# Two-layer graph network: weighted scatter-add, then tensor-product message passing, each normalised

A Trainium2 kernel in raw Bass, and a series of changes to it. Each change is traced through the code, then its result is given.

Five engine programs run under one Block and are ordered only by semaphores; the 200,704 padded edges are taken as 392 superblocks of 512, in 49 turns of 8. Layer 0 gathers rows of `x`, scales them by edge weight, merges duplicate keys with a matmul against the equality matrix `same`, and scatter-adds the result into four DRAM tables, which are then summed and normalised. During that sweep the edge scalars are also split into three bf16 parts through `es_f`, `es_r` and `es_b` and stored to `es_split`, which feeds the small network of layer 1. Most stage semaphores are primed by 6 and raised once per superblock, so `after(s)` = s + 7 means that superblock `s` has passed the stage. The code also holds a windowed path, `program(True)`, for targets that lie within 128 rows of their superblock's first one; `both` emits `program(False)` only.

## The inputs

The reference program's inputs, by name, type and shape:

~~~text
x: float32 [12500, 32]
src: int32 [200000]
dst: int32 [200000]
edge_attr_4: float32 [200000, 4]
edge_attr_8: float32 [200000, 8]
edge_weight: float32 [200000]
L1_gnn_fc_w1: float32 [8, 256]
L1_gnn_fc_w2: float32 [256, 256]
~~~

## The kernel

This version passes the check below.

~~~python
from contextlib import ExitStack
import concourse.bass as bass
from concourse import mybir
F32 = mybir.dt.float32
BF16 = mybir.dt.bfloat16
I32 = mybir.dt.int32
ALU = mybir.AluOpType
ACT = mybir.ActivationFunctionType
AX_X = mybir.AxisListType.X
P = 128
N, E, D = 12500, 200000, 32
MUL, BASIS, HID = 8, 8, 256
T = 4
SB = P * T
U = 8
TURNS = -(-E // (SB * U))
NSB = TURNS * U
EP = NSB * SB
NJ = -(-N // P)
NP = P * NJ
ROWS = NP + P
WIN = P
SLOTS = 4
RING = 8
PRIME = 6
EPS = 1e-5
ESCOLS = 8 * EP // P
ESPART = ESCOLS // TURNS
NSPLIT = 3
KROWS = NSPLIT * NSPLIT * BASIS
CHUNK = 4
def after(s):
    return s + (1 + PRIME)
def spread(ap, axis, count):
    ap = ap.unsqueeze(axis)
    shape = list(ap.shape)
    shape[axis] = count
    return ap.to_broadcast(shape)
def gnn_kernel(nc, x, src, dst, first, weight, sh, es, w1, w2, out):
    tables = [nc.dram_tensor(f"table{t}", [ROWS, D], F32, kind="Internal").ap() for t in range(T)]
    nodes1 = nc.dram_tensor("nodes1", [NP, D], F32, kind="Internal").ap()
    es_split = nc.dram_tensor("es_split", [NSPLIT * BASIS, EP], BF16, kind="Internal").ap()
    ctx = ExitStack()
    with ctx:
        def sb(name, shape, dt=F32):
            return ctx.enter_context(nc.sbuf_tensor(name, shape, dt))
        def sem(name):
            return ctx.enter_context(nc.semaphore(name))
        src_i = sb("src_i", [P, NSB * T], I32)
        dst_i = sb("dst_i", [P, NSB * T], I32)
        first_i = sb("first_i", [P, NSB], I32)
        rel = sb("rel", [P, NSB * T])
        nrel = sb("nrel", [P, NSB * T])
        wgt = sb("wgt", [P, NSB * T])
        sh_sb = sb("sh_sb", [P, NSB * T * 4])
        big = sb("big", [P, ROWS])
        x1 = sb("x1", [P, NJ * D])
        work = sb("work", [P, NJ * D])
        stat = sb("stat", [P, 4, NJ])
        iota_sb = sb("iota_sb", [P, P])
        tri = sb("tri", [P, P])
        ident = sb("ident", [P, P])
        identb = sb("identb", [P, P], BF16)
        onescol = sb("onescol", [P, 1])
        zeros = sb("zeros", [P, ROWS // P * D // 3])
        trash = sb("trash", [P, 1])
        eps = sb("eps", [P, 1])
        ext = sb("ext", [P, 8])
        flag_i = sb("flag_i", [1, 1], I32)
        w1s = sb("w1s", [KROWS, 6, HID])
        w1p = sb("w1p", [KROWS, NSPLIT, HID], BF16)
        w1m = sb("w1m", [KROWS, NSPLIT])
        w1k = sb("w1k", [KROWS, HID], BF16)
        w2s = sb("w2s", [P, 2, HID])
        keyf = sb("keyf", [P, 2, T])
        oh_b = sb("oh_b", [P, 2, T, WIN], BF16)
        oht = sb("oht", [P, 2, T, P])
        oh = sb("oh", [P, 2, T, WIN])
        same = sb("same", [P, SLOTS, T, P])
        sq = sb("sq", [P, T, WIN])
        junk = sb("junk", [P, T, P])
        dup = sb("dup", [P, 2, 3, T])
        xwin = sb("xwin", [P, SLOTS, D])
        msg = sb("msg", [P, 2, T, D])
        comb = sb("comb", [P, RING, T, D])
        sidx = sb("sidx", [P, RING, T], I32)
        gidx = sb("gidx", [P, SLOTS, T], I32)
        gat = sb("gat", [P, SLOTS, T, D])
        hs = sb("hs", [KROWS, 2, CHUNK * SB], BF16)
        hT = sb("hT", [P, 2, 2, SB])
        vv = sb("vv", [P, T, MUL, 3])
        vdot = sb("vdot", [P, T, MUL])
        prod_s = sb("prod_s", [P, T, MUL, 2 * MUL])
        prod_v = sb("prod_v", [P, T, 4, MUL, MUL])
        red = sb("red", [P, T, 9, MUL])
        es_sb = sb("es_sb", [P, 2 * ESPART])
        es_b = [sb(f"es_b{m}", [P, ESPART], BF16) for m in range(NSPLIT)]
        ps_w = ctx.enter_context(nc.psum_tensor("ps_w", [P, 4, 512], F32))
        ps_h = ctx.enter_context(nc.psum_tensor("ps_h", [P, 2, 512], F32))
        ps_d = ctx.enter_context(nc.psum_tensor("ps_d", [P, 512], F32))
        ps_a = ctx.enter_context(nc.psum_tensor("ps_a", [P, 512], F32))
        es_f = es_sb[:, 0:ESPART]
        es_r = es_sb[:, ESPART:2 * ESPART]
        iota_ps = ps_d[:, 0:P]
        oht_ps = ps_w[:, 0, 0:SB // 2].bitcast(BF16).rearrange("p (t e) -> p t e", t=T)
        x_ps = ps_w[:, 1, 0:T * D].rearrange("p (t f) -> p t f", t=T)
        key_ps0 = ps_w[:, 2, :].rearrange("p (t e) -> p t e", t=T)
        comb_ps0 = ps_w[:, 3, 0:T * D].rearrange("p (t f) -> p t f", t=T)
        key_ps1 = ps_a[:, :].rearrange("p (t e) -> p t e", t=T)
        comb_ps1 = ps_a[:, 0:T * D].rearrange("p (t f) -> p t f", t=T)
        s_edges, s_w, s_sh, s_wload, s_init = map(sem, ("s_edges", "s_w", "s_sh", "s_wload", "s_init"))
        s_const, s_iotab, s_zero, s_step, s_flag, s_flagps = map(
            sem, ("s_const", "s_iotab", "s_zero", "s_step", "s_flag", "s_flagps"))
        s_nrel, s_esdone = sem("s_nrel"), sem("s_esdone")
        s_w1k, s_w2, s_link, s_ext = sem("s_w1k"), sem("s_w2"), sem("s_link"), sem("s_ext")
        s_es, s_esa, s_esb, s_esr, s_esc, s_esout = map(
            sem, ("s_es", "s_esa", "s_esb", "s_esr", "s_esc", "s_esout"))
        s_tab = sem("s_tab")
        s_x1out, s_out = sem("s_x1out"), sem("s_out")
        s_turned, s_turned_read = sem("s_turned"), sem("s_turned_read")
        s_landed = [sem(f"s_landed{n}") for n in range(2)]
        s_centred = [sem(f"s_centred{n}") for n in range(2)]
        s_squared = [sem(f"s_squared{n}") for n in range(2)]
        s_summed = [sem(f"s_summed{n}") for n in range(2)]
        s_std = [sem(f"s_std{n}") for n in range(2)]
        s_normed = [sem(f"s_normed{n}") for n in range(2)]
        def layer_sems(n):
            return {name: sem(f"{name}{n}") for name in (
                "keyf", "oh", "oht_ps", "oht", "key_ps", "same", "key_free", "sidx", "x_ps",
                "msg", "comb_ps", "comb", "retired", "gidx", "hps0", "hps1", "ht0", "ht1",
                "w_ps", "w_free", "pre", "dot", "ps", "pv", "rs", "rv", "scaled",
                "cross", "outer", "sq", "asked", "acc", "added")}
        L = [layer_sems(0), layer_sems(1)]
        s_xwin = [sem(f"s_xwin{q}") for q in range(SLOTS)]
        s_gat = [[sem(f"s_gat{n}_{q}") for q in range(SLOTS)] for n in range(2)]
        s_scat = [[sem(f"s_scat{n}_{t}") for t in range(T)] for n in range(2)]
        s_hs = [sem(f"s_hs{b}") for b in range(2)]
        block = ctx.enter_context(nc.Block())
        def sweep(eng, step, head=0):
            for i in range(head):
                for k in range(U):
                    step(i * U + k, k, i, lambda d: True)
            with eng.Fori(head, TURNS - 1) as i:
                for k in range(U):
                    step(i * U + k, k, i, lambda d: True)
            for k in range(U):
                step((TURNS - 1) * U + k, k, TURNS - 1, lambda d: k + d < U)
        def uses(i, k):
            return i * (U // SLOTS) + k // SLOTS
        def both(eng, program):
            eng.wait_ge(s_flag, 1)
            flag = eng.value_load(flag_i[0:1, 0:1], min_val=0, max_val=1)
            program(False)
        @block.sync
        def _(eng):
            eng.dma_start(dst_i[:, :], dst).then_inc(s_edges, 16)
            eng.dma_start(first_i[:, :], first).then_inc(s_edges, 16)
            eng.dma_start(src_i[:, :], src).then_inc(s_edges, 16)
            eng.dma_start(wgt[:, :], weight).then_inc(s_w, 16)
            for q in range(NSPLIT * NSPLIT):
                eng.dma_start(w1s[q * BASIS:(q + 1) * BASIS, 0, :], w1).then_inc(s_wload, 16)
            eng.dma_start(w2s[:, :, :], w2.rearrange("(c p) n -> p c n", c=2)).then_inc(s_wload, 16)
            eng.dma_start(sh_sb[:, :], sh).then_inc(s_sh, 16)
            eng.dma_start(tables[0].rearrange("(p r) f -> p (r f)", p=P),
                          x.rearrange("(p r) f -> p (r f)", p=P)).then_inc(s_init, 16)
            eng.wait_ge(s_zero, 1)
            for t in range(1, T):
                eng.dma_start(tables[t].rearrange("(p a r) f -> p a (r f)", p=P, a=3),
                                      spread(zeros[:, :], 1, 3)).then_inc(s_init, 16)
            es_out = es_split.rearrange("(m r) (c n) -> m (r c) n", m=NSPLIT, c=P // BASIS)
            es_in = es.rearrange("r (c n) -> (r c) n", c=P // BASIS)
            def split_io(k, i):
                if k == 0:
                    eng.wait_ge(s_esdone, i * 2 + 1)
                    eng.dma_start(es_f, es_in[:, bass.ds(i * ESPART, ESPART)]).then_inc(s_es, 16)
                if k == U - 1:
                    eng.wait_ge(s_esc, i + 1)
                    eng.sem_inc(s_esdone, 1)
                    for m in range(NSPLIT):
                        eng.dma_start(es_out[m, :, bass.ds(i * ESPART, ESPART)], es_b[m][:, :]).then_inc(s_esout, 16)
                    eng.wait_ge(s_esout, i * (16 * NSPLIT) + 16 * NSPLIT)
                    eng.sem_inc(s_esdone, 1)
            def load_tables():
                for t in range(T):
                    eng.dma_start(big[:, t * NJ * D:(t + 1) * NJ * D],
                                  tables[t][0:NP, :].rearrange("(p r) f -> p (r f)", p=P)).then_inc(s_tab, 16)
            def program(fast):
                def window(s, k, i, more):
                    if fast:
                        base = eng.value_load(first_i[0:1, bass.ds(s, 1)], min_val=0, max_val=N - 1)
                        eng.wait_ge(L[0]["x_ps"], after(s - SLOTS))
                        eng.dma_start(xwin[:, k % SLOTS, :], x[bass.ds(base, WIN), :]).then_inc(s_xwin[k % SLOTS], 16)
                    split_io(k, i)
                eng.wait_ge(s_edges, 48)
                eng.sem_inc(s_esdone, 1)
                sweep(eng, window)
                eng.wait_ge(s_landed[0], 1)
                load_tables()
                eng.wait_ge(s_normed[0], 1)
                eng.dma_start(nodes1.rearrange("(p r) f -> p (r f)", p=P), x1[:, :]).then_inc(s_x1out, 16)
                if not fast:
                    eng.wait_ge(s_tab, 16 * T)
                    for t in range(T):
                        eng.dma_start(tables[t].rearrange("(p a r) f -> p a (r f)", p=P, a=3),
                                      spread(zeros[:, :], 1, 3)).then_inc(s_init, 16)
                def scalars(s, k, i, more):
                    if k % CHUNK:
                        return
                    eng.wait_ge(L[1]["hps1"], after(s - CHUNK - 1))
                    b = k // CHUNK
                    for m in range(NSPLIT):
                        eng.dma_start(hs[m * NSPLIT * BASIS:(m + 1) * NSPLIT * BASIS, b, :],
                                      es_split[:, bass.ds(s * SB, CHUNK * SB)]).then_inc(s_hs[b], 16)
                sweep(eng, scalars)
                if not fast:
                    eng.wait_ge(s_landed[1], 1)
                    load_tables()
                eng.wait_ge(s_normed[1], 1)
                eng.dma_start(out.rearrange("(p r) f -> p (r f)", p=P), work[:, :]).then_inc(s_out, 16)
                eng.wait_ge(s_x1out, 16)
                eng.wait_ge(s_out, 16)
            both(eng, program)
        @block.gpsimd
        def _(eng):
            nc.gpsimd.memset(zeros[:, :], 0.0).then_inc(s_zero, 1)
            nc.gpsimd.iota(iota_sb[:, :], pattern=[[1, P]], base=0, channel_multiplier=0,
                           allow_small_or_imprecise_dtypes=True).then_inc(s_const, 1)
            nc.gpsimd.iota(trash[:, :], pattern=[[0, 1]], base=NP, channel_multiplier=1,
                           allow_small_or_imprecise_dtypes=True).then_inc(s_const, 1)
            nc.gpsimd.memset(eps[:, :], EPS).then_inc(s_const, 1)
            nc.gpsimd.memset(onescol[:, :], 1.0).then_inc(s_const, 1)
            nc.gpsimd.memset(tri[:, :], 1.0).then_inc(s_const, 1)
            nc.gpsimd.memset(ident[:, :], 0.0).then_inc(s_const, 1)
            nc.gpsimd.memset(identb[:, :], 0.0).then_inc(s_const, 1)
            nc.gpsimd.memset(w1m[:, :], 1.0).then_inc(s_const, 1)
            eng.wait_ge(s_const, 8)
            nc.gpsimd.affine_select(out=tri[:, :], in_=tri[:, :], compare_op=ALU.is_gt, fill=0.0,
                                    base=0, pattern=[[-1, P]], channel_multiplier=1).then_inc(s_const, 1)
            for m in (ident, identb):
                nc.gpsimd.affine_select(out=m[:, :], in_=m[:, :], compare_op=ALU.not_equal, fill=1.0,
                                        base=0, pattern=[[-1, P]], channel_multiplier=1).then_inc(s_const, 1)
            nc.gpsimd.affine_select(out=w1m[:, :], in_=w1m[:, :], compare_op=ALU.is_ge, fill=0.0,
                                    base=0, pattern=[[-NSPLIT * BASIS, NSPLIT]],
                                    channel_multiplier=1).then_inc(s_const, 1)
            eng.wait_ge(s_const, 12)
            nc.gpsimd.affine_select(out=w1m[:, :], in_=w1m[:, :], compare_op=ALU.is_ge, fill=0.0,
                                    base=NSPLIT * BASIS - 1, pattern=[[NSPLIT * BASIS, NSPLIT]],
                                    channel_multiplier=-1).then_inc(s_const, 1)
            def gather(n, s, k, i, table):
                q = k % SLOTS
                eng.wait_ge(L[n]["gidx"], after(s))
                eng.wait_ge(L[n]["msg" if n == 0 else "pv"], after(s - SLOTS))
                eng.sem_inc(L[n]["asked"], 1)
                for t in range(T):
                    nc.gpsimd.indirect_dma_start(
                        out=gat[:, q, t, :], out_offset=None, in_=table,
                        in_offset=bass.IndirectOffsetOnAxis(ap=gidx[:, q, t:t + 1], axis=0),
                    ).then_inc(s_gat[n][q], 16)
            def first_one(s):
                return isinstance(s, int) and s == 0
            def scatter(n, s, k, head):
                q = k % RING
                eng.wait_ge(L[n]["comb"], after(s))
                eng.wait_ge(L[n]["sidx"], after(s))
                for t in range(T):
                    if head:
                        eng.wait_ge(s_init, 16 * T * (n + 1))
                    else:
                        eng.wait_ge(s_scat[n][t], s * 16)
                    eng.sem_inc(L[n]["retired"], 1)
                    nc.gpsimd.indirect_dma_start(
                        out=tables[t], out_offset=bass.IndirectOffsetOnAxis(ap=sidx[:, q, t:t + 1], axis=0),
                        in_=comb[:, q, t, :], in_offset=None, compute_op=ALU.add,
                    ).then_inc(s_scat[n][t], 16)
            def program(fast):
                eng.sem_inc(L[0]["retired"], (RING - 1) * T)
                if fast:
                    sweep(eng, lambda s, k, i, more: scatter(0, s, k, first_one(s)), head=1)
                else:
                    for k in range(2):
                        gather(0, k, k, 0, x)
                    def step(s, k, i, more):
                        if more(2):
                            gather(0, s + 2, k + 2, i, x)
                        scatter(0, s, k, first_one(s))
                    sweep(eng, step, head=1)
                for t in range(T):
                    eng.wait_ge(s_scat[0][t], NSB * 16)
                eng.sem_inc(s_landed[0], 1)
                eng.wait_ge(s_x1out, 16)
                if fast:
                    sweep(eng, lambda s, k, i, more: gather(1, s, k, i, nodes1))
                else:
                    eng.sem_inc(L[1]["retired"], (RING - 1) * T)
                    for k in range(2):
                        gather(1, k, k, 0, nodes1)
                    def step(s, k, i, more):
                        if more(2):
                            gather(1, s + 2, k + 2, i, nodes1)
                        scatter(1, s, k, first_one(s))
                    sweep(eng, step, head=1)
                    for t in range(T):
                        eng.wait_ge(s_scat[1][t], NSB * 16)
                    eng.sem_inc(s_landed[1], 1)
            both(eng, program)
        @block.scalar
        def _(eng):
            eng.wait_ge(s_const, 13)
            nc.scalar.activation(iota_ps, iota_sb[:, :], ACT.Copy).then_inc(s_iotab, 1)
            def split(k, i):
                if k == 1:
                    eng.wait_ge(s_es, i * 16 + 16)
                    nc.scalar.activation(es_b[0][:, :], es_f, ACT.Copy).then_inc(s_esa, 1)
                if k == 3:
                    eng.wait_ge(s_esr, i + 1)
                    nc.scalar.activation(es_b[1][:, :], es_r, ACT.Copy).then_inc(s_esb, 1)
            def index(n, s, k, i, ids):
                eng.wait_ge(L[n]["msg" if n == 0 else "pv"], after(s - SLOTS))
                nc.scalar.activation(gidx[:, k % SLOTS, :], ids[:, bass.ds(s * T, T)], ACT.Copy)\
                    .then_inc(L[n]["gidx"], 1)
            def one_hot_out(s, k):
                eng.wait_ge(L[0]["oht_ps"], after(s))
                eng.wait_ge(L[0]["x_ps"], after(s - 2))
                nc.scalar.activation(oht[:, k % 2, :, :], oht_ps, ACT.Copy).then_inc(L[0]["oht"], 1)
            def comb_out(n, s, k):
                eng.wait_ge(L[n]["comb_ps"], after(s))
                eng.wait_ge(L[n]["retired"], s * T + T)
                nc.scalar.activation(comb[:, k % RING, :, :], comb_ps0 if n == 0 else comb_ps1, ACT.Copy)\
                    .then_inc(L[n]["comb"], 1)
            def hidden(s, k):
                for c in range(2):
                    eng.wait_ge(L[1][f"hps{c}"], after(s))
                    nc.scalar.activation(hT[:, k % 2, c, :], ps_h[:, c, :], ACT.Relu,
                                         scale=(2.0 / BASIS) ** 0.5).then_inc(L[1][f"ht{c}"], 1)
            def one_hot(s, k):
                eng.wait_ge(L[1]["oh"], after(s - 1))
                for t in range(T):
                    last = nc.scalar.activation(sq[:, t, :], iota_sb[:, :], ACT.Square,
                                                bias=nrel[:, bass.ds(s * T + t, 1)])
                last.then_inc(L[1]["sq"], 1)
                eng.wait_ge(L[1]["sq"], after(s))
                eng.wait_ge(L[1]["acc"], after(s - 2))
                nc.scalar.activation(oh[:, k % 2, :, :], sq[:, :, :], ACT.Relu, scale=-1.0, bias=onescol[:, :])\
                    .then_inc(L[1]["oh"], 1)
            def norm(n):
                eng.wait_ge(s_centred[n], 1)
                nc.scalar.activation(big[:, 0:NJ * D], work[:, :], ACT.Square).then_inc(s_squared[n], 1)
                eng.wait_ge(s_summed[n], 1)
                nc.scalar.activation(stat[:, 2, :], stat[:, 1, :], ACT.Sqrt, bias=eps[:, :],
                                     scale=1.0 / D).then_inc(s_std[n], 1)
            def program(fast):
                eng.sem_inc(L[0]["comb"], PRIME)
                eng.sem_inc(L[0]["oht"], PRIME)
                eng.sem_inc(L[0]["gidx"], PRIME)
                eng.sem_inc(L[1]["gidx"], PRIME)
                eng.wait_ge(s_nrel, 1)
                eng.sem_inc(L[1]["comb"], PRIME)
                eng.sem_inc(L[1]["ht0"], PRIME)
                eng.sem_inc(L[1]["ht1"], PRIME)
                eng.sem_inc(L[1]["sq"], PRIME)
                eng.sem_inc(L[1]["oh"], PRIME)
                eng.wait_ge(s_edges, 48)
                if fast:
                    one_hot_out(0, 0)
                    one_hot_out(1, 1)
                else:
                    for k in range(3):
                        index(0, k, k, 0, dst_i)
                def step0(s, k, i, more):
                    if not fast and more(3):
                        index(0, s + 3, k + 3, i, dst_i)
                    if fast and more(2):
                        one_hot_out(s + 2, k + 2)
                    comb_out(0, s, k)
                    split(k, i)
                sweep(eng, step0)
                norm(0)
                for k in range(3):
                    index(1, k, k, 0, src_i)
                for k in range(2):
                    hidden(k, k)
                def step1(s, k, i, more):
                    if more(3):
                        index(1, s + 3, k + 3, i, src_i)
                    if more(2):
                        hidden(s + 2, k + 2)
                    if fast:
                        one_hot(s, k)
                    if not fast:
                        comb_out(1, s, k)
                sweep(eng, step1)
                norm(1)
            both(eng, program)
        @block.tensor
        def _(eng):
            eng.wait_ge(s_const, 13)
            eng.wait_ge(s_step, 4)
            nc.tensor.matmul(ps_a[0:1, 0:1], ext[:, 4:5], onescol[:, :], start=True, stop=True).then_inc(s_flagps, 1)
            def one_hot_turn(s, k):
                eng.wait_ge(L[0]["oh"], after(s))
                eng.wait_ge(L[0]["oht"], after(s - 1))
                for t in range(T):
                    last = nc.tensor.transpose(oht_ps[:, t, :], oh_b[:, k % 2, t, :], identb[:, :])
                last.then_inc(L[0]["oht_ps"], 1)
            def keys(n, s, k):
                eng.wait_ge(L[n]["keyf"], after(s))
                eng.wait_ge(L[n]["key_free"], after(s - 1))
                if n == 1:
                    eng.wait_ge(L[1]["comb"], after(s - 1))
                for t in range(T):
                    last = nc.tensor.transpose((key_ps0 if n == 0 else key_ps1)[:, t, :],
                                               keyf[:, k % 2, t:t + 1].to_broadcast([P, P]), ident[:, :])
                last.then_inc(L[n]["key_ps"], 1)
            def pick(s, k, i):
                eng.wait_ge(L[0]["oht"], after(s))
                eng.wait_ge(s_xwin[k % SLOTS], uses(i, k) * 16 + 16)
                eng.wait_ge(L[0]["msg"], after(s - 1))
                for t in range(T):
                    last = nc.tensor.matmul(x_ps[:, t, :], oht[:, k % 2, t, :], xwin[:, k % SLOTS, :],
                                            start=True, stop=True)
                last.then_inc(L[0]["x_ps"], 1)
            def combine(n, s, k):
                eng.wait_ge(L[n]["msg"], after(s))
                eng.wait_ge(L[n]["same"], after(s))
                eng.wait_ge(L[n]["comb"], after(s - 1))
                if n == 1:
                    eng.wait_ge(L[1]["key_free"], after(s))
                for t in range(T):
                    last = nc.tensor.matmul((comb_ps0 if n == 0 else comb_ps1)[:, t, :],
                                            same[:, k % SLOTS, t, :], msg[:, k % 2, t, :], start=True, stop=True)
                last.then_inc(L[n]["comb_ps"], 1)
            def hidden(s, k, i):
                b = k // CHUNK % 2
                if k % CHUNK == 0:
                    eng.wait_ge(s_hs[b], (i + k // U) * (16 * NSPLIT) + 16 * NSPLIT)
                for c in range(2):
                    eng.wait_ge(L[1][f"ht{c}"], after(s - 1))
                    nc.tensor.matmul(ps_h[:, c, :], w1k[:, c * P:(c + 1) * P],
                                     hs[:, b, k % CHUNK * SB:(k % CHUNK + 1) * SB], start=True, stop=True)\
                        .then_inc(L[1][f"hps{c}"], 1)
            def weights(s, k):
                for c in range(2):
                    eng.wait_ge(L[1][f"ht{c}"], after(s))
                eng.wait_ge(L[1]["pv"], after(s - 2))
                for t in range(T):
                    at = 2 * (k % 2) + t // 2
                    for c in range(2):
                        last = nc.tensor.matmul(ps_w[:, at, t % 2 * HID:(t % 2 + 1) * HID],
                                                hT[:, k % 2, c, t * P:(t + 1) * P], w2s[:, c, :],
                                                start=(c == 0), stop=(c == 1))
                last.then_inc(L[1]["w_ps"], 1)
            def window_sum(s, k):
                eng.wait_ge(L[1]["msg"], after(s))
                eng.wait_ge(L[1]["oh"], after(s))
                eng.wait_ge(L[1]["added"], after(s - 1))
                for t in range(T):
                    last = nc.tensor.matmul(ps_a[0:D, 0:WIN], msg[:, k % 2, t, :], oh[:, k % 2, t, :],
                                            start=(t == 0), stop=(t == T - 1))
                last.then_inc(L[1]["acc"], 1)
            def program(fast):
                for name in ("oht_ps", "key_ps", "x_ps", "comb_ps"):
                    eng.sem_inc(L[0][name], PRIME)
                for name in ("hps0", "hps1", "w_ps", "acc", "key_ps", "comb_ps"):
                    eng.sem_inc(L[1][name], PRIME)
                for k in range(2):
                    if fast:
                        one_hot_turn(k, k)
                    keys(0, k, k)
                if fast:
                    pick(0, 0, 0)
                def step0(s, k, i, more):
                    if more(2):
                        keys(0, s + 2, k + 2)
                    if fast and more(1):
                        pick(s + 1, k + 1, i)
                    combine(0, s, k)
                    if fast and more(2):
                        one_hot_turn(s + 2, k + 2)
                sweep(eng, step0)
                eng.wait_ge(s_w1k, 1)
                eng.wait_ge(s_w2, 1)
                eng.wait_ge(s_normed[0], 1)
                hidden(0, 0, 0)
                hidden(1, 1, 0)
                weights(0, 0)
                def step1(s, k, i, more):
                    if more(2):
                        hidden(s + 2, k + 2, i)
                    if more(1):
                        weights(s + 1, k + 1)
                    if fast:
                        window_sum(s, k)
                    else:
                        keys(1, s, k)
                        combine(1, s, k)
                sweep(eng, step1)
                if fast:
                    eng.wait_ge(L[1]["added"], after(NSB - 1))
                    eng.wait_ge(L[1]["pv"], after(NSB - 1))
                    acc_v = big[0:D, 0:NP].rearrange("f (p j) -> f j p", j=NJ)
                    for j in range(NJ):
                        if j % 16 == 0 and j >= 64:
                            eng.wait_ge(s_turned_read, j // 16 - 3)
                        last = nc.tensor.transpose(ps_w[:, j // 16 % 4, j % 16 * D:(j % 16 + 1) * D],
                                                   acc_v[:, j, :], ident[0:D, 0:D])
                        if j % 16 == 15 or j == NJ - 1:
                            last.then_inc(s_turned, 1)
            both(eng, program)
        @block.vector
        def _(eng):
            V = nc.vector
            eng.wait_ge(s_edges, 48)
            rel_v = rel[:, :].rearrange("p (s t) -> p s t", t=T)
            V.tensor_tensor(rel_v, dst_i[:, :].rearrange("p (s t) -> p s t", t=T),
                            spread(first_i[:, :], 2, T), ALU.subtract).then_inc(s_step, 1)
            eng.wait_ge(s_step, 1)
            V.tensor_scalar(nrel[:, :], rel[:, :], -1.0, None, ALU.mult).then_inc(s_nrel, 1)
            V.tensor_reduce(ext[:, 0:1], rel[:, :], AX_X, ALU.max).then_inc(s_step, 1)
            V.tensor_reduce(ext[:, 1:2], rel[:, :], AX_X, ALU.min).then_inc(s_step, 1)
            eng.wait_ge(s_step, 3)
            V.tensor_scalar(ext[:, 2:3], ext[:, 0:1], WIN - 0.5, None, ALU.is_gt).then_inc(s_ext, 1)
            V.tensor_scalar(ext[:, 3:4], ext[:, 1:2], -0.5, None, ALU.is_lt).then_inc(s_ext, 1)
            eng.wait_ge(s_ext, 2)
            V.tensor_tensor(ext[:, 4:5], ext[:, 2:3], ext[:, 3:4], ALU.add).then_inc(s_step, 1)
            eng.wait_ge(s_flagps, 1)
            V.tensor_scalar(flag_i[:, :], ps_a[0:1, 0:1], 0.5, None, ALU.is_gt).then_inc(s_flag, 1)
            eng.wait_ge(s_wload, 16 * 10)
            eng.wait_ge(s_const, 13)
            w = lambda j: w1s[:, j, :]
            chain = [0]
            def link(ins):
                chain[0] += 1
                ins.then_inc(s_link, 1)
                eng.wait_ge(s_link, chain[0])
            link(V.tensor_copy(w1p[:, 0, :], w(0)))
            link(V.tensor_tensor(w(1), w(0), w1p[:, 0, :], ALU.subtract))
            link(V.tensor_copy(w1p[:, 1, :], w(1)))
            link(V.tensor_tensor(w(2), w(1), w1p[:, 1, :], ALU.subtract))
            link(V.tensor_copy(w1p[:, 2, :], w(2)))
            link(V.tensor_scalar(w(3), w1p[:, 0, :], w1m[:, 0:1], None, ALU.mult))
            link(V.scalar_tensor_tensor(w(4), w1p[:, 1, :], w1m[:, 1:2], w(3), ALU.mult, ALU.add))
            V.scalar_tensor_tensor(w1k[:, :], w1p[:, 2, :], w1m[:, 2:3], w(4), ALU.mult, ALU.add)\
                .then_inc(s_w1k, 1)
            scale = (1.0 / HID ** 0.5) * (1.0 / 128.0) ** 0.5 / (E / N) ** 0.5
            link(V.tensor_scalar(w2s[:, :, :], w2s[:, :, :], scale, None, ALU.mult))
            V.tensor_scalar(w2s[:, :, 2 * MUL * MUL:3 * MUL * MUL], w2s[:, :, 2 * MUL * MUL:3 * MUL * MUL],
                            1.0 / 3.0 ** 0.5, None, ALU.mult).then_inc(s_w2, 1)
            def split(k, i):
                if k == 2:
                    eng.wait_ge(s_esa, i + 1)
                    V.tensor_tensor(es_r, es_f, es_b[0][:, :], ALU.subtract).then_inc(s_esr, 1)
                if k == 4:
                    eng.wait_ge(s_esb, i + 1)
                    V.tensor_tensor(es_b[2][:, :], es_r, es_b[1][:, :], ALU.subtract).then_inc(s_esc, 1)
            def key_cast(n, s, k, ids):
                eng.wait_ge(L[n]["sidx"], after(s - 2))
                V.tensor_copy(keyf[:, k % 2, :], ids[:, bass.ds(s * T, T)]).then_inc(L[n]["keyf"], 1)
            def one_hot(s, k):
                eng.wait_ge(L[0]["oht_ps"], after(s - 2))
                V.tensor_tensor(oh_b[:, k % 2, :, :], spread(iota_ps, 1, T),
                                spread(rel[:, bass.ds(s * T, T)], 2, WIN), ALU.is_equal)\
                    .then_inc(L[0]["oh"], 1)
            def dedupe(n, s, k):
                b = k % 2
                key_ps = key_ps0 if n == 0 else key_ps1
                eng.wait_ge(L[n]["keyf"], after(s))
                eng.wait_ge(L[n]["key_ps"], after(s))
                eng.wait_ge(L[n]["comb"], after(s - SLOTS))
                V.tensor_tensor(same[:, k % SLOTS, :, :], key_ps, spread(keyf[:, b, :], 2, P), ALU.is_equal)\
                    .then_inc(L[n]["same"], 1)
                for t in range(T):
                    last = V.scalar_tensor_tensor(junk[:, t, :], key_ps[:, t, :], keyf[:, b, t:t + 1], tri[:, :],
                                                  ALU.is_equal, ALU.mult, accum_out=dup[:, b, 0, t:t + 1])
                last.then_inc(L[n]["key_free"], 1)
                V.tensor_scalar(dup[:, b, 1, :], keyf[:, b, :], -1.0, trash[:, :], ALU.mult, ALU.add)\
                    .then_inc(L[n]["scaled"], 1)
                eng.wait_ge(L[n]["key_free"], after(s))
                eng.wait_ge(L[n]["scaled"], after(s * 2))
                V.scalar_tensor_tensor(dup[:, b, 2, :], dup[:, b, 0, :], 0.5, dup[:, b, 1, :],
                                       ALU.is_gt, ALU.mult).then_inc(L[n]["scaled"], 1)
                eng.wait_ge(L[n]["scaled"], after(s * 2 + 1))
                eng.wait_ge(L[n]["retired"], s * T + T)
                V.tensor_tensor(sidx[:, k % RING, :], dup[:, b, 2, :], keyf[:, b, :], ALU.add)\
                    .then_inc(L[n]["sidx"], 1)
            def message(s, k, i, fast):
                eng.wait_ge(L[0]["comb"], after(s - 2))
                if fast:
                    eng.wait_ge(L[0]["x_ps"], after(s))
                    rows = x_ps
                else:
                    eng.wait_ge(s_gat[0][k % SLOTS], uses(i, k) * 16 * T + 16 * T)
                    rows = gat[:, k % SLOTS, :, :]
                V.tensor_tensor(msg[:, k % 2, :, :], rows, spread(wgt[:, bass.ds(s * T, T)], 2, D), ALU.mult)\
                    .then_inc(L[0]["msg"], 1)
            def sh_at(s):
                return sh_sb[:, bass.ds(s * (4 * T), 4 * T)].rearrange("p (t c) -> p t c", t=T)
            def pre(s, k, i):
                q = k % SLOTS
                eng.wait_ge(s_gat[1][q], uses(i, k) * 16 * T + 16 * T)
                V.tensor_tensor(vv[:, :, :, :], gat[:, q, :, MUL:D].rearrange("p t (u i) -> p t u i", i=3),
                                spread(sh_at(s)[:, :, 1:4], 2, MUL), ALU.mult).then_inc(L[1]["pre"], 1)
            def tensor_product(s, k, between):
                q = k % SLOTS
                wv = ps_w[:, 2 * (k % 2):2 * (k % 2) + 2, :].rearrange("p b (t n) -> p (b t) n", t=2)
                m2 = MUL * MUL
                eng.wait_ge(L[1]["w_ps"], after(s))
                V.tensor_tensor(prod_s[:, :, :, :], wv[:, :, 0:2 * m2].rearrange("p t (u w) -> p t u w", u=MUL),
                                spread(gat[:, q, :, 0:MUL], 3, 2 * MUL), ALU.mult).then_inc(L[1]["ps"], 1)
                eng.wait_ge(L[1]["pre"], after(s))
                V.tensor_reduce(vdot[:, :, :], vv[:, :, :, :], AX_X, ALU.add).then_inc(L[1]["dot"], 1)
                vec = gat[:, q, :, MUL:D].rearrange("p t (u i) -> p t u i", i=3)
                for c in range(3):
                    V.tensor_tensor(prod_v[:, :, c, :, :],
                                    wv[:, :, 3 * m2:4 * m2].rearrange("p t (u w) -> p t u w", u=MUL),
                                    spread(vec[:, :, :, c], 3, MUL), ALU.mult)
                eng.wait_ge(L[1]["dot"], after(s))
                V.tensor_tensor(prod_v[:, :, 3, :, :], wv[:, :, 2 * m2:3 * m2].rearrange("p t (u w) -> p t u w", u=MUL),
                                spread(vdot[:, :, :], 3, MUL), ALU.mult).then_inc(L[1]["pv"], 1)
                eng.wait_ge(L[1]["ps"], after(s))
                V.tensor_reduce(red[:, :, 0:2, :].rearrange("p t c w -> p t (c w)"),
                                prod_s[:, :, :, :].rearrange("p t u n -> p t n u"), AX_X, ALU.add)\
                    .then_inc(L[1]["rs"], 1)
                eng.wait_ge(L[1]["pv"], after(s))
                V.tensor_reduce(red[:, :, 2:6, :], prod_v[:, :, :, :, :].rearrange("p t c u w -> p (t c) w u"),
                                AX_X, ALU.add).then_inc(L[1]["rv"], 1)
                eng.wait_ge(L[1]["rs"], after(s))
                V.tensor_tensor(red[:, :, 6:9, :], spread(red[:, :, 0, :], 2, 3),
                                spread(sh_at(s)[:, :, 1:4], 3, MUL), ALU.mult).then_inc(L[1]["cross"], 1)
                eng.wait_ge(L[1]["rv"], after(s))
                V.tensor_tensor(red[:, :, 1:5, :].rearrange("p t c w -> p t (c w)"),
                                red[:, :, 1:5, :].rearrange("p t c w -> p t (c w)"),
                                spread(sh_at(s)[:, :, 0], 2, 4 * MUL), ALU.mult).then_inc(L[1]["outer"], 1)
                between()
                eng.wait_ge(L[1]["cross"], after(s))
                eng.wait_ge(L[1]["outer"], after(s))
                V.tensor_tensor(msg[:, k % 2, :, :], red[:, :, 1:5, :].rearrange("p t c w -> p t (c w)"),
                                red[:, :, 5:9, :].rearrange("p t c w -> p t (c w)"), ALU.add)\
                    .then_inc(L[1]["msg"], 1)
            def add_window(s, k):
                base = eng.value_load(first_i[0:1, bass.ds(s, 1)], min_val=0, max_val=N - 1)
                eng.wait_ge(L[1]["acc"], after(s))
                eng.wait_ge(L[1]["added"], after(s - 1))
                V.tensor_tensor(big[0:D, bass.ds(base, WIN)], ps_a[0:D, 0:WIN], big[0:D, bass.ds(base, WIN)],
                                ALU.add).then_inc(L[1]["added"], 1)
            def table_sum():
                for t in range(1, T):
                    V.tensor_tensor(work[:, :], big[:, 0:NJ * D] if t == 1 else work[:, :],
                                    big[:, t * NJ * D:(t + 1) * NJ * D], ALU.add).then_inc(s_link, 1)
                    chain[0] += 1
                    eng.wait_ge(s_link, chain[0])
            def norm(n, dest):
                zv = work[:, :].rearrange("p (j f) -> p j f", f=D)
                link(V.tensor_reduce(stat[:, 0, :], zv, AX_X, ALU.add))
                link(V.tensor_scalar(stat[:, 3, :], stat[:, 0, :], -1.0 / D, None, ALU.mult))
                V.tensor_tensor(zv, zv, spread(stat[:, 3, :], 2, D), ALU.add).then_inc(s_centred[n], 1)
                eng.wait_ge(s_squared[n], 1)
                V.tensor_reduce(stat[:, 1, :], big[:, 0:NJ * D].rearrange("p (j f) -> p j f", f=D),
                                AX_X, ALU.add).then_inc(s_summed[n], 1)
                eng.wait_ge(s_std[n], 1)
                link(V.reciprocal(stat[:, 3, :], stat[:, 2, :]))
                V.tensor_tensor(dest[:, :].rearrange("p (j f) -> p j f", f=D), zv,
                                spread(stat[:, 3, :], 2, D), ALU.mult).then_inc(s_normed[n], 1)
            def program(fast):
                saved = chain[0]
                for name in ("keyf", "oh", "same", "key_free", "scaled", "sidx", "msg"):
                    eng.sem_inc(L[0][name], PRIME)
                for name in ("keyf", "same", "key_free", "scaled", "sidx", "msg", "pre", "dot", "ps",
                             "pv", "rs", "rv", "cross", "outer", "added"):
                    eng.sem_inc(L[1][name], PRIME)
                eng.wait_ge(s_iotab, 1)
                eng.wait_ge(s_w, 16)
                def prepare(s, k):
                    key_cast(0, s, k, src_i)
                    if fast:
                        one_hot(s, k)
                for k in range(2):
                    prepare(k, k)
                    dedupe(0, k, k)
                message(0, 0, 0, fast)
                prepare(2, 2)
                def step0(s, k, i, more):
                    if more(3):
                        prepare(s + 3, k + 3)
                    if more(1):
                        message(s + 1, k + 1, i, fast)
                    if more(2):
                        dedupe(0, s + 2, k + 2)
                    split(k, i)
                sweep(eng, step0)
                eng.wait_ge(s_tab, 16 * T)
                table_sum()
                norm(0, x1)
                if fast:
                    link(V.memset(big[0:D, :], 0.0))
                eng.wait_ge(s_sh, 16)
                def step1(s, k, i, more, head=False):
                    if not fast:
                        key_cast(1, s, k, dst_i)
                        dedupe(1, s, k)
                    pre(s, k, i)
                    first_s = isinstance(s, int) and s == 0
                    tensor_product(s, k, lambda: fast and not first_s and add_window(s - 1, k))
                sweep(eng, step1, head=1)
                if fast:
                    add_window(NSB - 1, U - 1)
                if fast:
                    for g in range(-(-NJ // 16)):
                        eng.wait_ge(s_turned, g + 1)
                        j0, j1 = 16 * g, min(NJ, 16 * g + 16)
                        part = ps_w[:, g % 4, 0:(j1 - j0) * D].rearrange("p (j f) -> p j f", f=D)
                        last = add_nodes(j0, j1, part)
                        last.then_inc(s_turned_read, 1)
                    eng.wait_ge(s_turned_read, -(-NJ // 16))
                else:
                    eng.wait_ge(s_tab, 32 * T)
                    table_sum()
                    link(V.tensor_copy(big[:, 0:NJ * D], work[:, :]))
                    link(add_nodes(0, NJ, big[:, 0:NJ * D].rearrange("p (j f) -> p j f", f=D)))
                norm(1, work)
                chain[0] = saved
            def add_nodes(j0, j1, part):
                xv = x1[:, j0 * D:j1 * D].rearrange("p (j f) -> p j f", f=D)
                wv = work[:, j0 * D:j1 * D].rearrange("p (j f) -> p j f", f=D)
                V.tensor_tensor(wv[:, :, 0:MUL], xv[:, :, 0:MUL], part[:, :, 0:MUL], ALU.add)
                return V.tensor_tensor(wv[:, :, MUL:D].rearrange("p j (w i) -> p j w i", i=3),
                                       xv[:, :, MUL:D].rearrange("p j (w i) -> p j w i", i=3),
                                       part[:, :, MUL:D].rearrange("p j (i w) -> p j w i", i=3), ALU.add)
            both(eng, program)
def kernel(x, src, dst, edge_attr_4, edge_attr_8, edge_weight, L1_gnn_fc_w1, L1_gnn_fc_w2):
    import numpy as np
    import concourse.bacc as bacc
    from concourse.bass_utils import run_bass_kernel_spmd
    def edges(a, how="constant"):
        a = np.pad(np.asarray(a), [(0, EP - E)] + [(0, 0)] * (a.ndim - 1), mode=how)
        return a.reshape(NSB, P, T, -1)
    def on_partitions(a):
        return np.ascontiguousarray(a.transpose(1, 0, 2, 3).reshape(P, -1))
    targets = edges(dst, "edge")
    w2 = np.asarray(L1_gnn_fc_w2).reshape(HID, 4, MUL, MUL)
    w2 = np.concatenate([w2[:, 2::-2].transpose(0, 2, 1, 3).reshape(HID, -1),
                         w2[:, 1].reshape(HID, -1), w2[:, 3].reshape(HID, -1)], axis=1)
    arrays = {
        "x": np.pad(np.asarray(x), [(0, ROWS - N), (0, 0)]),
        "src": on_partitions(edges(src)),
        "dst": on_partitions(targets),
        "first": np.ascontiguousarray(np.broadcast_to(targets[:, 0, 0, 0], (P, NSB))),
        "weight": on_partitions(edges(edge_weight)),
        "sh": on_partitions(edges(edge_attr_4)),
        "es": np.ascontiguousarray(edges(edge_attr_8).transpose(3, 0, 2, 1).reshape(BASIS, EP)),
        "w1": np.ascontiguousarray(L1_gnn_fc_w1),
        "w2": np.ascontiguousarray(w2),
    }
    nc = bacc.Bacc("TRN2", target_bir_lowering=False, num_devices=1)
    args = [nc.dram_tensor(name, a.shape, mybir.dt.from_np(a.dtype), kind="ExternalInput").ap()
            for name, a in arrays.items()]
    out = nc.dram_tensor("out", (NP, D), F32, kind="ExternalOutput").ap()
    gnn_kernel(nc, *args, out)
    r = run_bass_kernel_spmd(nc, [arrays], core_ids=[0])
    return r.results[0]["out"][0:N]
~~~

## The check

Each version is built for the chip and then run in the instruction-level simulator with its race detector on. The run must end, and the outputs must be finite and agree with the reference within bounds. A version can fail by a data race (a PSUM bank conflict among them), a semaphore race, a deadlock, NaN or inf, wrong values, a read of memory that it has not written, or a refusal by the build. The simulator fills memory that was never written with NaN and refuses most reads of bytes that still belong to an earlier tile.

## Change 1, to the kernel above

~~~diff
--- before.py
+++ after.py
@@ -171,7 +171,7 @@
             es_in = es.rearrange("r (c n) -> (r c) n", c=P // BASIS)
             def split_io(k, i):
                 if k == 0:
-                    eng.wait_ge(s_esdone, i * 2 + 1)
+                    eng.wait_ge(s_esdone, i + 1)
                     eng.dma_start(es_f, es_in[:, bass.ds(i * ESPART, ESPART)]).then_inc(s_es, 16)
                 if k == U - 1:
                     eng.wait_ge(s_esc, i + 1)
~~~

The change lowers the count of `s_esdone` that `split_io` waits for before loading `es_f` in turn `i` from `i * 2 + 1` to `i + 1`. Two things are to be checked: whether the `es_f` load still follows the last reads of `es_f` in the turn before, and whether `es_b` is rewritten only after the stores counted by `s_esout` have read it.

`es_f` is read twice in a turn: by the scalar copy into `es_b[0]`, which raises `s_esa`, and by the vector subtraction into `es_r`, which waits for `s_esa` and raises `s_esr`. The copy into `es_b[1]` waits for `s_esr`, and the subtraction into `es_b[2]` waits for `s_esb` and raises `s_esc`. The sync engine passes `eng.wait_ge(s_esc, i + 1)` at `k == U - 1` before it reaches the next turn's load, so both reads have ended. `s_esdone` is raised by the sync engine alone and stands at 2i + 1 when turn `i` begins, never below i + 1; the lowered count neither blocks nor removes an order.

The three stores of a turn raise `s_esout` by 3 × 16 = 48, and the engine waits for 48(i + 1), the full count, before it issues the next load of `es_f`. `es_b[0]` is rewritten after that load's `s_es`, `es_b[1]` after `s_esr` and `es_b[2]` after `s_esb`, a chain that begins at the load. Every rewrite follows the stores' reads.

Verdict: it passes the check.

Result: the version passed the check.

## Change 2, to the kernel above

~~~diff
--- before.py
+++ after.py
@@ -150,7 +150,10 @@
         def both(eng, program):
             eng.wait_ge(s_flag, 1)
             flag = eng.value_load(flag_i[0:1, 0:1], min_val=0, max_val=1)
-            program(False)
+            with eng.If(flag == 0):
+                program(True)
+            with eng.Else():
+                program(False)
         @block.sync
         def _(eng):
             eng.dma_start(dst_i[:, :], dst).then_inc(s_edges, 16)
@@ -333,7 +336,6 @@
                     nc.scalar.activation(hT[:, k % 2, c, :], ps_h[:, c, :], ACT.Relu,
                                          scale=(2.0 / BASIS) ** 0.5).then_inc(L[1][f"ht{c}"], 1)
             def one_hot(s, k):
-                eng.wait_ge(L[1]["oh"], after(s - 1))
                 for t in range(T):
                     last = nc.scalar.activation(sq[:, t, :], iota_sb[:, :], ACT.Square,
                                                 bias=nrel[:, bass.ds(s * T + t, 1)])
@@ -553,7 +555,6 @@
                     eng.wait_ge(s_esb, i + 1)
                     V.tensor_tensor(es_b[2][:, :], es_r, es_b[1][:, :], ALU.subtract).then_inc(s_esc, 1)
             def key_cast(n, s, k, ids):
-                eng.wait_ge(L[n]["sidx"], after(s - 2))
                 V.tensor_copy(keyf[:, k % 2, :], ids[:, bass.ds(s * T, T)]).then_inc(L[n]["keyf"], 1)
             def one_hot(s, k):
                 eng.wait_ge(L[0]["oht_ps"], after(s - 2))
~~~

The change makes `both` emit `program(True)` and `program(False)` under a branch on `flag`, and removes one wait each from the scalar `one_hot` and from `key_cast`. Two things are to be checked: whether the `Square` writes of `sq` come after the preceding step's `Relu` has finished reading it, and whether `key_cast` overwrites a `keyf` slot only after every reader from two steps earlier is done.

The scalar `step1` calls `hidden(s + 2, k + 2)` before `one_hot(s, k)`. The matmuls it waits for are issued after `window_sum` of step s − 1, which has waited for that step's `oh`, so the `Relu` is ordered. `if more(2):` drops the call at steps 390 and 391, and there no wait separates the `Square` writes from the preceding `Relu`. That is a second fault, but it lies in layer 1, after the whole first sweep.

`dedupe(0, 1, 1)` ends with the addition into `sidx`, which reads `keyf[:, 1, :]`; the last vector operation awaited is the one before it, through `scaled`. Next come `message` for step 0, `prepare(2, 2)`, and in `step0` `prepare(3, 3)`, whose `key_cast` writes slot 3 % 2 = 1. The waits between are on `comb`, on `x_ps` or `s_gat`, and on `oht_ps`; none depends on that addition. The write is unordered against the read in either branch. The Trainium skill's VectorE page reports that one intervening operation cures even a stale same-engine read, and at least two intervene, so harm on a chip is unlikely; the detector's rule is broken.

Verdict: it fails with a data race.

Result: the version failed with a data race.

~~~text
RaceCondition: Single-core race (core 0)
WRITE(keyf) without proper synchronization with prior op READ(keyf) which is DVE instruction #38, but this WRITE is only synchronized with DVE instructions through #37.
Prior Instruction I-6432 : DVE TensorTensor wait:S[retired0]>=8 out=[dt.int32@sidx_set+4:[[32, 128], [1, 4]]] in=[dt.float32@dup_set+20:[[24, 128], [1, 4]], dt.float32@keyf_set+4:[[8, 128], [1, 4]]] op=AluOpType.add  update:S[sidx0]++1
Current Instruction I-6444 : DVE TensorCopy out=[dt.float32@keyf_set+4:[[8, 128], [1, 4]]] in=[dt.int32@src_i_set:R[DVE_tmp_6453][[1568, 128], [1, 4]]]  update:S[keyf0]++1
  Fil
~~~

## Change 3, to the kernel above

~~~diff
--- before.py
+++ after.py
@@ -150,7 +150,10 @@
         def both(eng, program):
             eng.wait_ge(s_flag, 1)
             flag = eng.value_load(flag_i[0:1, 0:1], min_val=0, max_val=1)
-            program(False)
+            with eng.If(flag == 0):
+                program(True)
+            with eng.Else():
+                program(False)
         @block.sync
         def _(eng):
             eng.dma_start(dst_i[:, :], dst).then_inc(s_edges, 16)
@@ -553,7 +556,6 @@
                     eng.wait_ge(s_esb, i + 1)
                     V.tensor_tensor(es_b[2][:, :], es_r, es_b[1][:, :], ALU.subtract).then_inc(s_esc, 1)
             def key_cast(n, s, k, ids):
-                eng.wait_ge(L[n]["sidx"], after(s - 2))
                 V.tensor_copy(keyf[:, k % 2, :], ids[:, bass.ds(s * T, T)]).then_inc(L[n]["keyf"], 1)
             def one_hot(s, k):
                 eng.wait_ge(L[0]["oht_ps"], after(s - 2))
@@ -662,6 +664,7 @@
                                 spread(stat[:, 3, :], 2, D), ALU.mult).then_inc(s_normed[n], 1)
             def program(fast):
                 saved = chain[0]
+                eng.sem_inc(s_esc, 1)
                 for name in ("keyf", "oh", "same", "key_free", "scaled", "sidx", "msg"):
                     eng.sem_inc(L[0][name], PRIME)
                 for name in ("keyf", "same", "key_free", "scaled", "sidx", "msg", "pre", "dot", "ps",
~~~

The change emits both programs under a branch on `flag`, removes the `sidx` wait from `key_cast`, and adds one increment of `s_esc` at the start of the vector program. Two things are to be checked: whether the `s_esc` wait in `split_io` holds the stores until the same turn's `es_b` is complete, and whether `key_cast` writes a `keyf` slot only after its earlier readers are done.

`s_esc` now gets one increment in advance and one per turn from the subtraction into `es_b[2]` at `k == 4`. `split_io` still waits for i + 1, which the advance and the i earlier turns supply. In turn 0 the count is 1 before any `es_b` is complete, so the stores are not held. On the `program(True)` branch that fault is met later: at `k` = 7 the sync engine first waits for `x_ps` at `after(3)`, whose `pick` waits for `msg` of step 2, a vector operation in `step0` of step 1.

In `step0` of step 0, before that, `prepare(3, 3)` calls `key_cast`, which writes `keyf[:, 1, :]`. Its last reader is the addition into `sidx` in `dedupe(0, 1, 1)`. The latest vector operation waited for is the `scaled` one just before that addition; the later waits on `comb`, `x_ps` and `oht_ps` do not depend on it. So write and read are a data race. Three vector operations stand between them on an in-order queue, so harm on a chip is unlikely; the rule broken is the detector's.

Verdict: it fails with a data race.

Result: the version failed with a data race.

~~~text
RaceCondition: Single-core race (core 0)
WRITE(keyf) without proper synchronization with prior op READ(keyf) which is DVE instruction #38, but this WRITE is only synchronized with DVE instructions through #37.
Prior Instruction I-6449 : DVE TensorTensor wait:S[retired0]>=8 out=[dt.int32@sidx_set+4:[[32, 128], [1, 4]]] in=[dt.float32@dup_set+20:[[24, 128], [1, 4]], dt.float32@keyf_set+4:[[8, 128], [1, 4]]] op=AluOpType.add  update:S[sidx0]++1
Current Instruction I-6461 : DVE TensorCopy out=[dt.float32@keyf_set+4:[[8, 128], [1, 4]]] in=[dt.int32@src_i_set:R[DVE_tmp_6470][[1568, 128], [1, 4]]]  update:S[keyf0]++1
  Fil
~~~

## Change 4, on top of change 1

~~~diff
--- before.py
+++ after.py
@@ -111,7 +111,7 @@
         s_edges, s_w, s_sh, s_wload, s_init = map(sem, ("s_edges", "s_w", "s_sh", "s_wload", "s_init"))
         s_const, s_iotab, s_zero, s_step, s_flag, s_flagps = map(
             sem, ("s_const", "s_iotab", "s_zero", "s_step", "s_flag", "s_flagps"))
-        s_nrel, s_esdone = sem("s_nrel"), sem("s_esdone")
+        s_nrel = sem("s_nrel")
         s_w1k, s_w2, s_link, s_ext = sem("s_w1k"), sem("s_w2"), sem("s_link"), sem("s_ext")
         s_es, s_esa, s_esb, s_esr, s_esc, s_esout = map(
             sem, ("s_es", "s_esa", "s_esb", "s_esr", "s_esc", "s_esout"))
@@ -150,7 +150,10 @@
         def both(eng, program):
             eng.wait_ge(s_flag, 1)
             flag = eng.value_load(flag_i[0:1, 0:1], min_val=0, max_val=1)
-            program(False)
+            with eng.If(flag == 0):
+                program(True)
+            with eng.Else():
+                program(False)
         @block.sync
         def _(eng):
             eng.dma_start(dst_i[:, :], dst).then_inc(s_edges, 16)
@@ -171,15 +174,13 @@
             es_in = es.rearrange("r (c n) -> (r c) n", c=P // BASIS)
             def split_io(k, i):
                 if k == 0:
-                    eng.wait_ge(s_esdone, i + 1)
+                    eng.wait_ge(s_esc, i + 1)
                     eng.dma_start(es_f, es_in[:, bass.ds(i * ESPART, ESPART)]).then_inc(s_es, 16)
                 if k == U - 1:
-                    eng.wait_ge(s_esc, i + 1)
-                    eng.sem_inc(s_esdone, 1)
+                    eng.wait_ge(s_esc, i + 2)
                     for m in range(NSPLIT):
                         eng.dma_start(es_out[m, :, bass.ds(i * ESPART, ESPART)], es_b[m][:, :]).then_inc(s_esout, 16)
                     eng.wait_ge(s_esout, i * (16 * NSPLIT) + 16 * NSPLIT)
-                    eng.sem_inc(s_esdone, 1)
             def load_tables():
                 for t in range(T):
                     eng.dma_start(big[:, t * NJ * D:(t + 1) * NJ * D],
@@ -192,8 +193,8 @@
                         eng.dma_start(xwin[:, k % SLOTS, :], x[bass.ds(base, WIN), :]).then_inc(s_xwin[k % SLOTS], 16)
                     split_io(k, i)
                 eng.wait_ge(s_edges, 48)
-                eng.sem_inc(s_esdone, 1)
                 sweep(eng, window)
+                eng.wait_ge(s_esout, 48 * TURNS)
                 eng.wait_ge(s_landed[0], 1)
                 load_tables()
                 eng.wait_ge(s_normed[0], 1)
@@ -333,7 +334,6 @@
                     nc.scalar.activation(hT[:, k % 2, c, :], ps_h[:, c, :], ACT.Relu,
                                          scale=(2.0 / BASIS) ** 0.5).then_inc(L[1][f"ht{c}"], 1)
             def one_hot(s, k):
-                eng.wait_ge(L[1]["oh"], after(s - 1))
                 for t in range(T):
                     last = nc.scalar.activation(sq[:, t, :], iota_sb[:, :], ACT.Square,
                                                 bias=nrel[:, bass.ds(s * T + t, 1)])
@@ -553,7 +553,6 @@
                     eng.wait_ge(s_esb, i + 1)
                     V.tensor_tensor(es_b[2][:, :], es_r, es_b[1][:, :], ALU.subtract).then_inc(s_esc, 1)
             def key_cast(n, s, k, ids):
-                eng.wait_ge(L[n]["sidx"], after(s - 2))
                 V.tensor_copy(keyf[:, k % 2, :], ids[:, bass.ds(s * T, T)]).then_inc(L[n]["keyf"], 1)
             def one_hot(s, k):
                 eng.wait_ge(L[0]["oht_ps"], after(s - 2))
@@ -662,6 +661,7 @@
                                 spread(stat[:, 3, :], 2, D), ALU.mult).then_inc(s_normed[n], 1)
             def program(fast):
                 saved = chain[0]
+                eng.sem_inc(s_esc, 1)
                 for name in ("keyf", "oh", "same", "key_free", "scaled", "sidx", "msg"):
                     eng.sem_inc(L[0][name], PRIME)
                 for name in ("keyf", "same", "key_free", "scaled", "sidx", "msg", "pre", "dot", "ps",
~~~

The change emits both programs, replaces `s_esdone` with `s_esc` raised once in advance, adds a final `s_esout` wait, and removes waits from the scalar `one_hot` and `key_cast`. Two things are to be checked: whether the `s_esc` counts order every load of `es_f` and store of `es_b` in its turn, and whether `sq` and `keyf` are overwritten only after their earlier readers finish.

`s_esc` starts at 1 and gains one per turn from the subtraction into `es_b[2]`. The load in turn `i` waits for i + 1, which means i finished turns, so `es_f` has been read. The stores wait for i + 2, so this turn's `es_b` is complete. The in-turn `s_esout` wait for 48(i + 1) precedes the next load, from which every later write of `es_b` follows. The added wait for 48 × 49 = 2352 equals the last in-turn wait. These counts hold.

`sq` loses its order at step 390, where `if more(2):` drops the `hidden` call whose `hps0` wait implied the `Relu` of step 389. That fault lies in layer 1. `keyf` is met first, at the start of layer 0: the addition into `sidx` in `dedupe(0, 1, 1)` reads `keyf[:, 1, :]`, and `key_cast` for step 3 writes the same slot. The last vector wait reaches no further than the `scaled` operation before that addition; the waits on `comb`, `x_ps` or `s_gat`, and `oht_ps` do not depend on it. The detector sees a race, although at least two vector operations intervene on an in-order queue and harm on a chip is unlikely.

Verdict: it fails with a data race.

Result: the version failed with a data race.

~~~text
RaceCondition: Single-core race (core 0)
WRITE(keyf) without proper synchronization with prior op READ(keyf) which is DVE instruction #38, but this WRITE is only synchronized with DVE instructions through #37.
Prior Instruction I-6421 : DVE TensorTensor wait:S[retired0]>=8 out=[dt.int32@sidx_set+4:[[32, 128], [1, 4]]] in=[dt.float32@dup_set+20:[[24, 128], [1, 4]], dt.float32@keyf_set+4:[[8, 128], [1, 4]]] op=AluOpType.add  update:S[sidx0]++1
Current Instruction I-6433 : DVE TensorCopy out=[dt.float32@keyf_set+4:[[8, 128], [1, 4]]] in=[dt.int32@src_i_set:R[DVE_tmp_6442][[1568, 128], [1, 4]]]  update:S[keyf0]++1
  Fil
~~~

## Change 5, to the kernel above

This one passes the check and is taken as given; a later change starts from it.

~~~diff
--- before.py
+++ after.py
@@ -333,7 +333,6 @@
                     nc.scalar.activation(hT[:, k % 2, c, :], ps_h[:, c, :], ACT.Relu,
                                          scale=(2.0 / BASIS) ** 0.5).then_inc(L[1][f"ht{c}"], 1)
             def one_hot(s, k):
-                eng.wait_ge(L[1]["oh"], after(s - 1))
                 for t in range(T):
                     last = nc.scalar.activation(sq[:, t, :], iota_sb[:, :], ACT.Square,
                                                 bias=nrel[:, bass.ds(s * T + t, 1)])
~~~

## Change 6, on top of change 5

~~~diff
--- before.py
+++ after.py
@@ -150,7 +150,10 @@
         def both(eng, program):
             eng.wait_ge(s_flag, 1)
             flag = eng.value_load(flag_i[0:1, 0:1], min_val=0, max_val=1)
-            program(False)
+            with eng.If(flag == 0):
+                program(True)
+            with eng.Else():
+                program(False)
         @block.sync
         def _(eng):
             eng.dma_start(dst_i[:, :], dst).then_inc(s_edges, 16)
~~~

The change makes `both` emit `program(True)` and `program(False)` under a branch on `flag`, in a version whose scalar `one_hot` does not wait on `L[1]["oh"]`. Two things are to be checked: whether the `Square` writes of `sq` come after the preceding step's `Relu` has finished reading it, and whether the semaphore counts in `program(True)` satisfy every wait on all five engines.

For steps with `more(2)`, the scalar `step1` runs `hidden(s + 2, k + 2)` before `one_hot(s, k)`. The tensor engine issues those matmuls after `window_sum` of step s − 1, which waited for `oh` at `after(s - 1)`, so the `hps0` wait implies that the preceding `Relu` has read `sq`. The last turn starts at 48 × 8 = 384, and there `more(2)` is `k + 2 < 8`, false from k = 6. At step 390 both `index` and `hidden` are skipped. The first `Square` then follows the `Relu` of step 389 directly. The scalar engine's last waits were on `sq` at `after(389)`, which covers the four `Square` operations, and on `acc` at `after(387)`. Neither covers that `Relu`, so `sq` is overwritten without an order against its read.

The counts themselves are met. `oh` is still primed by 6 and raised 392 times for `window_sum`; `added` gets 391 raises in the sweep and one from `add_window(NSB - 1, U - 1)`; `s_turned` gets 7 for its seven groups. Nothing blocks: a run on the `program(True)` branch reaches step 390 and races on `sq`.

Verdict: it fails with a data race.

Result: the version failed with a data race.

~~~text
RaceCondition: Single-core race (core 0)
WRITE(sq) without proper synchronization with prior op READ(sq) which is Activation instruction #4011, but this WRITE is only synchronized with Activation instructions through #4010.
Prior Instruction I-4060 : ACT Activation wait:S[acc1]>=394 out=[dt.float32@oh_set+512:[[1024, 128], [1, 512]]] in=[dt.float32@sq_set:[[512, 128], [1, 512]], dt.float32@onescol_set:[[1, 128], [1, 1]], -1, 0] func=ActivationFunctionType.Relu  update:S[oh1]++1
Current Instruction I-4061 : ACT Activation out=[dt.float32@sq_set:[[512, 128], [1, 128]]] in=[dt.float32@iota_sb_set:[[128, 128], [1, 128]], dt.float32@nrel_set+1560:[[1568, 128], [1, 1]], 1, 0] func=ActivationFunctionType.Square 
~~~

## Change 7, to the kernel above

~~~diff
--- before.py
+++ after.py
@@ -150,7 +150,10 @@
         def both(eng, program):
             eng.wait_ge(s_flag, 1)
             flag = eng.value_load(flag_i[0:1, 0:1], min_val=0, max_val=1)
-            program(False)
+            with eng.If(flag == 0):
+                program(True)
+            with eng.Else():
+                program(False)
         @block.sync
         def _(eng):
             eng.dma_start(dst_i[:, :], dst).then_inc(s_edges, 16)
@@ -192,8 +195,8 @@
                         eng.dma_start(xwin[:, k % SLOTS, :], x[bass.ds(base, WIN), :]).then_inc(s_xwin[k % SLOTS], 16)
                     split_io(k, i)
                 eng.wait_ge(s_edges, 48)
-                eng.sem_inc(s_esdone, 1)
                 sweep(eng, window)
+                eng.wait_ge(s_esout, 48 * TURNS)
                 eng.wait_ge(s_landed[0], 1)
                 load_tables()
                 eng.wait_ge(s_normed[0], 1)
~~~

The change makes `both` emit both programs under a branch on `flag`, removes the increment of `s_esdone` before the sync engine's first sweep, and adds a wait on `s_esout` after it. Two things are to be checked: whether `s_esdone` reaches the count that `split_io` awaits in every turn, the first included, and whether `s_esout` reaches `48 * TURNS` by the end of the sweep.

`s_esdone` is raised only inside `split_io`, at `k == U - 1`, by the sync engine itself. Turn 0 at `k == 0` waits for i * 2 + 1 = 1 with the count at 0. Both increments of turn 0 stand behind this wait on the same engine, so it can never pass, and `split_io` is called in either branch.

In `program(True)`, `window` has by then loaded only `xwin` slot 0. The tensor engine does `pick(0, 0, 0)`, bringing `x_ps` to 7, and then stops in `pick` for step 1, because `s_xwin[1]` is 0 and must be 16. The vector engine stops in `message` for step 1, which needs `x_ps` at 8. The scalar engine stops in `one_hot_out` for step 2: `oht_ps` is 8 and must be 9, and that transpose stands behind the stuck `pick`. `comb_out` for step 0 follows it, so `comb` stays at 6 and the first scatter, which needs 7, stops as well.

`s_esout` would reach 48 × 49 = 2352 from three stores of 16 per turn, but no store is issued. All five engines stay parked.

Verdict: it deadlocks.

Result: the version deadlocked.

~~~text
DeadlockException: Deadlock detected!
simulate(): machine quiescent with 5 timeline(s) still parked — deadlock:
  Core 0: SP waits for an instruction of its own.
  The program has branches, so an instruction said to be still to come may never run.
  Core 0: SP is stuck at I-9934 (FusedRegOps, just before kernel.py:178): s_esdone (Sem112) is 0 and must be >= 1. SP I-277 (EventSemaphore, just before kernel.py:183) would add 1, but comes 52 instructions after this wait, on the same engine; 7 more instructions would add to it.
  Core 0: DVE is stuck at I-10092 (FusedRegOps, just before kernel.py:596): x_ps0 (Sem148) is 7 and must be >= 8. PE I-4661 (Matmult, kernel.py:422) would add 1, but comes 4 instructions after I-4656, where PE is stuck; 15 more instructions would add to it.
[cut]
~~~

## Change 8, to the kernel above

~~~diff
--- before.py
+++ after.py
@@ -150,7 +150,10 @@
         def both(eng, program):
             eng.wait_ge(s_flag, 1)
             flag = eng.value_load(flag_i[0:1, 0:1], min_val=0, max_val=1)
-            program(False)
+            with eng.If(flag == 0):
+                program(True)
+            with eng.Else():
+                program(False)
         @block.sync
         def _(eng):
             eng.dma_start(dst_i[:, :], dst).then_inc(s_edges, 16)
~~~

The change makes `both` emit `program(True)` and `program(False)` under a branch on `flag`, where before it emitted `program(False)` alone. Two things are to be checked: whether the increments in each branch satisfy every wait when all five engines branch on `flag_i`, and whether the waits in `program(True)` order each reuse of `oht`, `xwin`, `sq`, `keyf`, `ps_a` and `big`.

All five engines wait for `s_flag` and load the same `flag_i`, so they take one branch together, and `chain[0] = saved` restarts the `s_link` count for the other. In `program(True)` the semaphores awaited at `after(s)` are primed by 6 and raised once per step, reaching 398 = `after(391)`. `added` gets 391 raises in the sweep and one after it. `s_init` reaches 64 for the first scatter, and `s_turned` reaches 7. In `program(False)` the second zeroing brings `s_init` to 128 and the second load brings `s_tab` to 128 = 32 × T.

`oht` has two slots and `one_hot_out` waits for `x_ps` of s − 2; `xwin` has four and `window` waits for `x_ps` of s − 4; `pick` is their reader. `sq` is rewritten after `oh` of s − 1, raised by its reading `Relu`. `key_cast` waits for `sidx` of s − 2, the slot's last read. `window_sum` waits for `added` of s − 1, so `ps_a` has been read, and `add_window` waits for it before updating `big`. The final transposes wait for all 392 additions.

Verdict: it passes the check.

Result: the version passed the check.

## Change 9, on top of change 8

~~~diff
--- before.py
+++ after.py
@@ -174,11 +174,10 @@
             es_in = es.rearrange("r (c n) -> (r c) n", c=P // BASIS)
             def split_io(k, i):
                 if k == 0:
-                    eng.wait_ge(s_esdone, i * 2 + 1)
+                    eng.wait_ge(s_esdone, i + 1)
                     eng.dma_start(es_f, es_in[:, bass.ds(i * ESPART, ESPART)]).then_inc(s_es, 16)
                 if k == U - 1:
                     eng.wait_ge(s_esc, i + 1)
-                    eng.sem_inc(s_esdone, 1)
                     for m in range(NSPLIT):
                         eng.dma_start(es_out[m, :, bass.ds(i * ESPART, ESPART)], es_b[m][:, :]).then_inc(s_esout, 16)
                     eng.wait_ge(s_esout, i * (16 * NSPLIT) + 16 * NSPLIT)
@@ -336,7 +335,6 @@
                     nc.scalar.activation(hT[:, k % 2, c, :], ps_h[:, c, :], ACT.Relu,
                                          scale=(2.0 / BASIS) ** 0.5).then_inc(L[1][f"ht{c}"], 1)
             def one_hot(s, k):
-                eng.wait_ge(L[1]["oh"], after(s - 1))
                 for t in range(T):
                     last = nc.scalar.activation(sq[:, t, :], iota_sb[:, :], ACT.Square,
                                                 bias=nrel[:, bass.ds(s * T + t, 1)])
~~~

The change has `split_io` increment `s_esdone` once per turn and wait for `i + 1`, and removes the `L[1]["oh"]` wait from the scalar `one_hot`. Two things are to be checked: whether `s_esdone` reaches `i + 1` in each turn only once `es_f` and `es_b` are free, and whether the `Square` writes of `sq` come after the preceding step's `Relu` has finished reading it.

`s_esdone` gets 1 before the sweep and 1 at the end of each turn, so it stands at i + 1 when turn `i` begins, exactly what `split_io` waits for. The turn's increment follows `eng.wait_ge(s_esc, i + 1)`, raised by the subtraction into `es_b[2]` after both reads of `es_f`. It also follows the `s_esout` wait for 48(i + 1), which needs all three stores in full. When the next load goes out, `es_f` and `es_b` are free.

`sq` is a single buffer. In most steps `hidden(s + 2, k + 2)` precedes `one_hot(s, k)`, and its matmuls come after `window_sum` of step s − 1 has waited for `oh`, which orders the preceding `Relu`. In the last turn, steps 384 to 391, `more(2)` is false from k = 6, so at step 390 the call is gone, and `index` with it. The `Square` writes of step 390 then stand directly behind the `Relu` of step 389. The scalar engine's last waits were for that step's `sq`, raised by the last `Square` before the `Relu`, and for `acc` of step 387. Nothing says that the `Relu` has finished reading, so the write to `sq` races with it.

Verdict: it fails with a data race.

Result: the version failed with a data race.

~~~text
RaceCondition: Single-core race (core 0)
WRITE(sq) without proper synchronization with prior op READ(sq) which is Activation instruction #4011, but this WRITE is only synchronized with Activation instructions through #4010.
Prior Instruction I-4048 : ACT Activation wait:S[acc1]>=394 out=[dt.float32@oh_set+512:[[1024, 128], [1, 512]]] in=[dt.float32@sq_set:[[512, 128], [1, 512]], dt.float32@onescol_set:[[1, 128], [1, 1]], -1, 0] func=ActivationFunctionType.Relu  update:S[oh1]++1
Current Instruction I-4049 : ACT Activation out=[dt.float32@sq_set:[[512, 128], [1, 128]]] in=[dt.float32@iota_sb_set:[[128, 128], [1, 128]], dt.float32@nrel_set+1560:[[1568, 128], [1, 1]], 1, 0] func=ActivationFunctionType.Square 
~~~
